# A change to a kernel

A Trainium2 kernel in raw Bass. Each change is traced through the code before it is run; then its result is given, and at the end why.

## The inputs

The reference program's inputs, by name, type and shape:

~~~text
L0_attn_x: float32 [4, 1024, 128]
L0_attn_ln_g: float32 [128]
L0_attn_ln_b: float32 [128]
L0_attn_Wq: float32 [128, 128]
L0_attn_bq: float32 [128]
L0_attn_Wk: float32 [128, 128]
L0_attn_bk: float32 [128]
L0_attn_Wv: float32 [128, 128]
L0_attn_bv: float32 [128]
L0_ffn_g_shared: float32 [128]
L0_ffn_W1_s: float32 [2, 128, 512]
L0_ffn_b1_s: float32 [2, 512]
L0_ffn_W2_s: float32 [2, 512, 128]
L0_ffn_b2_s: float32 [2, 128]
L0_ffn_g_routed: float32 [128]
L0_ffn_W1_r: float32 [8, 128, 512]
L0_ffn_b1_r: float32 [8, 512]
L0_ffn_W2_r: float32 [8, 512, 128]
L0_ffn_b2_r: float32 [8, 128]
L0_ffn_centroids: float32 [128, 8]
~~~

## The kernel

This version passes the check below. Parts that the changes do not touch are left out, as marked.

~~~python
import math
import struct
from contextlib import ExitStack
import concourse.bass as bass
from concourse import mybir
F32 = mybir.dt.float32
F32R = mybir.dt.float32r
BF16 = mybir.dt.bfloat16
ALU = mybir.AluOpType
ACT = mybir.ActivationFunctionType
AX = mybir.AxisListType
P = 128
B, T, D = 4, 1024, 128
H, DH = 16, 8
TILES = T // P
HALF = 512
EPS = 1e-5
EPS_RMS = 1.1920929e-07
SCALE = 1.0 / math.sqrt(DH)
HEADS = B * H
PARTS = 3
STACK = PARTS * PARTS * DH
BIAS = STACK
TWO_ONES = struct.unpack("f", struct.pack("I", 0x3F803F80))[0]
SLOTS = 4
VCOLS = 32
QUARTER = T // 4
E_SHARED, E_ROUTED, TOPK = 2, 8, 2
EXPERTS = E_SHARED + E_ROUTED
HID = 512
HCH = HID // P
GROUP = 512
GROUPS = B * T // GROUP
GTILES = GROUP // P
def after(eng, sem, count):
    if not isinstance(count, int) or count > 0:
        eng.wait_ge(sem, count)
# ... lines 38 to 58 left out
RING = [("half", n) for n in range(8)] + [("rows", 0)] + [("half", n) for n in range(8, 12)] + [("turn", 0)] + \
# ... lines 60 to 70 left out
def transformer_block(nc, x, ln_g, ln_b, Wq, bq, Wk, bk, Wv, bv, g_shared, W1_s, b1_s, W2_s, b2_s,
                      g_routed, W1_r, b1_r, W2_r, b2_r, centroids, out):
    ctx = ExitStack()
    with ctx:
        top = [nc.sbuf_base + 31 & ~31]
        def sb(name, shape, dt, at=None):
            size = int(np_size(shape[1:])) * (2 if dt == BF16 else 4)
            offset = top[0] if at is None else at
            if at is None:
                top[0] += (size + 31) // 32 * 32
            return nc.alloc_sbuf_tensor_at(name, shape, dt, offset=offset)
        def pb(name, shape=(P, HALF)):
            return ctx.enter_context(nc.psum_tensor(name, list(shape), F32))
        def sem(name):
            return ctx.enter_context(nc.semaphore(name))
        q_scr = nc.dram_tensor("q_scr", (B, H, PARTS, DH, T), BF16, kind="Internal").ap()
        k_scr = nc.dram_tensor("k_scr", (B, H, PARTS, DH, T), BF16, kind="Internal").ap()
        x_res = sb("x_res", [P, B * TILES, D], F32)
        ident = sb("ident", [P, P], F32)
        identb = sb("identb", [P, P], BF16)
        cols = sb("cols", [P, 4], F32)
        base_loop = top[0]
        y_all = sb("y_all", [P, HEADS, TILES, DH], F32)
        v_all = sb("v_all", [P, HEADS, TILES, DH], F32)
        qs = [sb(f"qs{i}", [P, T], BF16) for i in range(SLOTS)]
        ks = [sb(f"ks{i}", [P, T], BF16) for i in range(SLOTS)]
        base_probs = top[0]
# ... lines 98 to 102 left out
        zeros = sb("zeros", [P, TILES], F32)
        mrest = sb("mrest", [P, TILES], F32)
        mrows = [sb(f"mrows{i}", [PARTS * TILES, P], BF16) for i in range(2)]
        o_sb = sb("o_sb", [P, QUARTER], F32)
        rsum = sb("rsum", [P, 2, 4], F32)
        w1_high = sb("w1_high", [P, EXPERTS, HID], F32R)
        w1_raw = sb("w1_raw", [P, EXPERTS, HID], F32)
        w1_low = sb("w1_low", [P, EXPERTS, HID], F32R, at=top[0] - EXPERTS * HID * 4)
        w2_high = sb("w2_high", [P, EXPERTS, HCH, D], F32R)
        w2_raw = sb("w2_raw", [P, EXPERTS, HCH, D], F32)
        w2_low = sb("w2_low", [P, EXPERTS, HCH, D], F32R, at=top[0] - EXPERTS * HID * 4)
        g_cols = sb("g_cols", [P, 2], F32)
        b_rows = sb("b_rows", [EXPERTS * (HCH + 1), P], F32)
        b_cols = sb("b_cols", [P, EXPERTS * (HCH + 1)], F32)
# ... lines 117 to 127 stand in the diff
        hid = sb("hid", [P, 2, HCH, GROUP], F32, at=at)
        hid_low = sb("hid_low", [P, 2, HCH, GROUP], F32R, at=at); at += 2 * HID * 16
        hid_high = sb("hid_high", [P, 2, HCH, GROUP], F32R, at=at); at += 2 * HID * 16
        r_tok = sb("r_tok", [P, GTILES, D], F32, at=at); at += GTILES * D * 4
        rT = sb("rT", [P, GROUP], F32, at=at); at += GROUP * 4
        gT = sb("gT", [E_ROUTED, GROUP], F32, at=at); at += GROUP * 4
        route = sb("route", [P, 8, GTILES, E_ROUTED], F32, at=at); at += 8 * GTILES * E_ROUTED * 4
        pairs = sb("pairs", [P, 3, GTILES, E_ROUTED, E_ROUTED], F32, at=at); at += 3 * GTILES * E_ROUTED ** 2 * 4
        assert at <= base_probs
# ... lines 137 to 153 stand in the diff
        turn_ps = s1[RING.index(("turn", 0)) % 3][:, 0:2 * P]
        def ring_bank(g, n):
            if isinstance(g, int) and g < 2:
                return (g * HALVES + n) % 3
            return RING.index(("half", n)) % 3
# ... lines 159 to 179 stand in the diff
        parts_out = [sem(f"parts_out{i}") for i in range(2)]
        qk_in = [sem(f"qk_in{i}") for i in range(SLOTS)]
        bias_in = [sem(f"bias_in{i}") for i in range(SLOTS)]
        s1_full = sem("s1_full")
        half_done = sem("half_done")
        max_done = sem("max_done")
# ... lines 186 to 197 left out
        w_in = [sem(f"w_in{i}") for i in range(4)]
        ffn_in = sem("ffn_in")
        w_scaled = sem("w_scaled")
        w_high = sem("w_high")
# ... lines 202 to 207 left out
        bn3_done = sem("bn3_done")
        ln3_step = sem("ln3_step")
        ln3_root = sem("ln3_root")
# ... lines 211 to 224 left out
        gate_here = [sem(f"gate_here{i}") for i in range(E_ROUTED)]
# ... lines 226 to 231 left out
        acc_step = sem("acc_step")
        acc_turned = sem("acc_turned")
# ... lines 234 to 261 stand in the diff
            sp.dma_start(b_rows[EXPERTS * HCH:EXPERTS * HCH + E_SHARED, :], b2_s).then_inc(ffn_in, 16)
            sp.dma_start(b_rows[EXPERTS * HCH + E_SHARED:, :], b2_r).then_inc(ffn_in, 16)
# ... lines 264 to 276 stand in the diff
                if not exists(g):
                    return
                after(sp, s2_full, HALVES * (g - SLOTS + 1))
                for i in range(PARTS):
                    rows = slice(i * PARTS * DH, (i + 1) * PARTS * DH)
                    src = q_heads[g, i, :, :].unsqueeze(0).to_broadcast([PARTS, DH, T])
                    sp.dma_start(qs[u][rows, :], src).then_inc(qk_in[u], 16)
                src = k_heads[g, :, :].unsqueeze(0).to_broadcast([PARTS, PARTS * DH, T])
                sp.dma_start(ks[u][0:STACK, :], src).then_inc(qk_in[u], 16)
            def bias_rows(g, u):
                if not exists(g):
                    return
# ... lines 289 to 297 stand in the diff
                bias_rows(g + 1, (u + 1) % SLOTS)
            over_heads(sp, head)
            gates_by_group = gates_scr.rearrange("e (g n) -> g e n", g=GROUPS)
            out_by_group = out.rearrange("b (g t p) d -> (b g) p t d", p=P, t=GTILES)
            def spread_gates(group):
                sp.wait_ge(gT_ready, group + 1)
                sp.dma_start(gates_by_group[group, :, :], gT[:, :]).then_inc(gates_out, 16)
                sp.wait_ge(gates_out, 16 * (group + 1))
# ... lines 306 to 311 left out
            with sp.Fori(0, GROUPS - 1) as group:
                spread_gates(group + 1)
                sp.wait_ge(group_done, group + 1)
# ... lines 315 to 317 left out
            sp.wait_ge(group_done, GROUPS)
            sp.dma_start(out_by_group[GROUPS - 1, :, :, :], x_res[:, (GROUPS - 1) * GTILES:, :]).then_inc(stored, 16)
            sp.wait_ge(stored, 16 * GROUPS)
        @block.gpsimd
        def _(pool):
            nc.gpsimd.memset(ident[:], 0.0).then_inc(ident0, 1)
            nc.gpsimd.memset(identb[:], 0.0).then_inc(ident0, 1)
            pool.wait_ge(ident0, 2)
# ... lines 326 to 336 stand in the diff
                                    pattern=[[1, E_ROUTED], [-1, E_ROUTED]], channel_multiplier=0
                                    ).then_inc(before_ready, 1)
            pool.wait_ge(ffn_in, 16 * 7)
# ... lines 340 to 354 stand in the diff
                if not exists(g):
                    return
                after(pool, pv_done, 4 * (g - 1))
                nc.gpsimd.tensor_copy(vst[u % 2][:, :, 0:DH], v_all[:, g, :, :]).then_inc(vst_ready, 1)
            def split_max(g, u):
# ... lines 360 to 364 left out
                nc.gpsimd.tensor_tensor(mparts[i][:, 0, :], negmax[i][:], zeros[:], ALU.add).then_inc(split_step, 1)
# ... lines 366 to 369 left out
                nc.gpsimd.tensor_tensor(mparts[i][:, 1, :], mrest[:], zeros[:], ALU.add).then_inc(split_step, 1)
# ... lines 371 to 373 left out
            pool.wait_ge(v_ready, 2 * B)
# ... lines 375 to 382 left out
            def add_result(group, e):
                if e < E_SHARED:
                    return
                pool.wait_ge(y_read, group * (E_ROUTED + 1) + e - E_SHARED + 2)
                nc.gpsimd.tensor_tensor(acc[:], acc[:], gated[:], ALU.add).then_inc(acc_step, 1)
# ... lines 388 to 417 stand in the diff
                act.wait_ge(pv_done, 4 * (g + 1))
                after(act, t_full, g)
                nc.scalar.copy(o_sb[:], o_ps[:, 0:QUARTER]).then_inc(o_copied, 1)
            def head(g, u):
                for c in range(TILES):
                    if c == 3:
                        copy_o(g - 1)
                    after(act, pv_done, 4 * (g - 1) + c // 2 + 1)
                    for half in range(2):
                        n = 2 * c + half
                        act.wait_ge(s2_full, HALVES * g + n + 1)
                        nc.scalar.activation(probs[:, c, half * HALF:(half + 1) * HALF], s2[n % 4][:, :], ACT.Exp,
# ... lines 430 to 437 stand in the diff
            nc.scalar.copy(b_cols[:], bank[0][:, 0:EXPERTS * (HCH + 1)]).then_inc(b_cols_ready, 1)
            copy_o(HEADS - 1)
            roots3(0, 1)
            def take_rows(n):
# ... lines 442 to 444 left out
                nc.scalar.copy(rT[:, :], t_ps[:, :]).then_inc(rT_ready, 1)
# ... lines 446 to 448 left out
            def exp_scores(n):
                act.wait_ge(route_step, ROUTE_STEPS * n + 1)
                nc.scalar.activation(route[:, 1, :, :], route[:, 0, :, :], ACT.Exp, scale=-1.0).then_inc(score_exp, 1)
            def take_gates(n):
                act.wait_ge(gt_full, n + 1)
                after(act, gates_out, 16 * n)
                nc.scalar.copy(gT[:, :], t_ps[0:E_ROUTED, :]).then_inc(gT_ready, 1)
            take_rows(0)
            exp_scores(0)
            def up(group, e):
                step = group * EXPERTS + e
                for k in range(HCH + 1):
                    if k == 0 and e == 7 and has_next(group):
                        exp_scores(group + 1)
                    if k < HCH:
                        act.wait_ge(up_full, HCH * step + k + 1)
                        if k == 0:
                            after(act, down_done, step - 1)
                        nc.scalar.activation(hid[:, e % 2, k, :], up_ps[k][:, :], ACT.Gelu,
                                             bias=b_cols[:, e * HCH + k:e * HCH + k + 1]).then_inc(gelu_done, 1)
                    if k > 0:
                        act.wait_ge(gelu_done, HCH * step + k)
                        nc.scalar.copy(hid_high[:, e % 2, k - 1, :], hid[:, e % 2, k - 1, :]).then_inc(high_done, 1)
# ... lines 472 to 478 left out
                    take_gates(group + 1)
            act.wait_ge(x1_done, B)
# ... lines 481 to 559 stand in the diff
                if n == 0:
                    after(dve, split_done, g - 1)
# ... lines 562 to 573 left out
            def normalise_out(g):
# ... lines 575 to 578 left out
                nc.vector.reciprocal(rsum[:, :, :].unsqueeze(3), o[:, :, :, DH:DH + 1]).then_inc(rsum_done, 1)
# ... lines 580 to 587 left out
            def head(g, u):
                for kind, n in RING:
                    if kind == "half":
                        half_max(g + 2, u, n)
                    elif kind == "rows":
                        copy_rows(g + 1, u + 1)
                    else:
# ... lines 595 to 638 stand in the diff
                    for b in range(2):
                        residual(b)
                        statistics(b)
# ... lines 642 to 653 stand in the diff
                wide = [P, GTILES, D]
                factor = lambda i: small_groups[:, n, i, :].unsqueeze(2).to_broadcast(wide)
                xg = x_groups[:, n, :, :]
                V.tensor_tensor(r_tok[:, :, :], xg, factor(3), ALU.mult).then_inc(scale_step, 1)
                V.tensor_tensor(xg, xg, factor(1), ALU.mult).then_inc(scale_step, 1)
                dve.wait_ge(scale_step, 2 * n + 1)
                V.tensor_tensor(r_tok[:, :, :], r_tok[:, :, :], factor(5), ALU.add).then_inc(r_ready, 1)
                dve.wait_ge(scale_step, 2 * n + 2)
                V.tensor_tensor(xg, xg, factor(0), ALU.add).then_inc(x_sum_ready, 1)
            def split_rows(n):
                dve.wait_ge(rT_high_ready, n + 1)
                groups = [r[:, :].rearrange("p (g n) -> p g n", n=GROUP)[:, n, :] for r in (rT_low, rT_high)]
                V.tensor_tensor(groups[0], rT[:, :], groups[1].bitcast(F32), ALU.subtract).then_inc(rT_split, 1)
            rt = lambda i: route[:, i, :, :]
            def take_scores(n):
                dve.wait_ge(score_full, n + 1)
                V.tensor_tensor(rt(0), score_ps, small_groups[:, n, 9, :].unsqueeze(2).to_broadcast([P, GTILES, E_ROUTED]),
                                ALU.mult).then_inc(route_step, 1)
            def gates(n):
                steps = [ROUTE_STEPS * n + 1]
                def rlink(ins):
                    steps[0] = steps[0] + 1
                    ins.then_inc(route_step, 1)
# ... lines 677 to 702 left out
            def low(group, e):
                step = group * EXPERTS + e
                for k in range(HCH):
                    dve.wait_ge(high_done, HCH * step + k + 1)
                    V.tensor_tensor(hid_low[:, e % 2, k, :], hid[:, e % 2, k, :], hid_high[:, e % 2, k, :].bitcast(F32),
                                    ALU.subtract).then_inc(low_done, 1)
# ... lines 709 to 712 left out
                if has_next(group):
# ... lines 714 to 719 left out
                    elif e == 7:
                        gates(group + 1)
                if is_first(group):
                    if e == 0:
# ... lines 724 to 732 stand in the diff
                bank = max(e - E_SHARED + 1, 0) % 3
                dve.wait_ge(down_done, EXPERTS * group + e + 1)
                if e == 1:
                    after(dve, acc_turned, group)
# ... lines 737 to 744 left out
            def finish(group):
# ... lines 746 to 750 left out
                V.tensor_tensor(xg, t_ps[:, :], xg, ALU.add).then_inc(group_done, 1)
            over_groups(dve, low)
            gather(GROUPS - 1, EXPERTS - 1)
            finish(GROUPS - 1)
# ... lines 755 to 787 stand in the diff
                    if place < 0 and not (isinstance(g, int) and g <= 0):
                        g, place = g - 1, place + len(RING)
                    last = result(g, place) if place >= 0 else result(-1, place + len(RING))
                    if last is not None:
# ... lines 792 to 799 left out
            def scores(g, u, n):
                if not exists(g):
                    return
                if n == 0:
                    pe.wait_ge(qk_in[u], 16 * (g - u + SLOTS))
# ... lines 805 to 818 left out
            def weigh(g, u, k):
# ... lines 820 to 825 left out
                for c in (2 * k, 2 * k + 1):
                    for j in range(4):
                        last = mm(o_ps[32 * j:32 * j + VCOLS, 0:QUARTER], vst[u % 2][:, c, :],
                                  probs[:, c, j * QUARTER:(j + 1) * QUARTER], start=(c == 0), stop=(c == TILES - 1))
                last.then_inc(pv_done, 1)
# ... lines 831 to 840 left out
            def turn(g):
# ... lines 842 to 844 left out
                bank_free(g + 1, RING.index(("turn", 0)))
# ... lines 846 to 852 stand in the diff
                    scores(g, g, n)
            rows_of_max(0, 0)
            def head(g, u):
                ahead = (u + 2) % SLOTS
# ... lines 857 to 872 left out
            nc.tensor.transpose(bank[0][:, 0:rows], b_rows[:, :], ident[0:rows, 0:rows]).then_inc(bias_turned, 1)
# ... lines 874 to 878 left out
            def turn_rows(n):
                pe.wait_ge(r_ready, n + 1)
                for t in range(GTILES):
                    last = nc.tensor.transpose(t_ps[:, t * P:(t + 1) * P], r_tok[:, t, :], ident[:])
                last.then_inc(rt_full, 1)
            def route_rows(n):
                pe.wait_ge(rT_ready, n + 1)
                for t in range(GTILES):
                    last = mm(score_ps[:, t, :], rT[:, t * P:(t + 1) * P], cent[:, :], start=True, stop=True)
                last.then_inc(score_full, 1)
            def turn_gates(n):
                pe.wait_ge(gates_ready, n + 1)
                for t in range(GTILES):
                    last = nc.tensor.transpose(t_ps[0:E_ROUTED, t * P:(t + 1) * P], route[:, 2, t, :], ident[:])
# ... lines 893 to 898 left out
            def step(group, e):
                number = group * EXPERTS + e
                if e == 0:
                    pe.wait_ge(rT_split, group + 1)
                for k in range(HCH):
                    after(pe, gelu_done, HCH * (number - 1) + k + 1)
                    ks_ = slice(k * P, (k + 1) * P)
                    high, low = w1_high[:, e, ks_], w1_low[:, e, ks_]
# ... lines 907 to 926 left out
            def down(group, e):
                if isinstance(group, int) and group < 0:
                    return
                number = group * EXPERTS + e
# ... lines 931 to 934 left out
                for k in range(HCH):
                    pe.wait_ge(low_done, HCH * number + k + 1)
                    high, low = w2_high[:, e, k, :], w2_low[:, e, k, :]
# ... lines 938 to 940 left out
                    last = mm(y_ps[index % 3], low, hid_high[:, e % 2, k, :], start=False, stop=final)
                last.then_inc(down_done, 1)
            def turn_acc(group):
# ... lines 944 to 950 left out
                for t in range(GTILES):
                    last = nc.tensor.transpose(t_ps[:, t * P:(t + 1) * P], acc[:, t * P:(t + 1) * P], ident[:])
# ... lines 953 to 979 left out
~~~

## The check

Each version is built for the chip and then run in the instruction-level simulator with its race detector on. The run must end, and the outputs must be finite and agree with the reference within bounds. A version can fail by a data race, a semaphore race, a deadlock, NaN or inf, wrong values, a read of memory that it has not written, or a refusal by the build. The simulator fills memory that was never written with NaN and refuses most reads of bytes that still belong to an earlier tile.

## Change 1, to the kernel above

~~~diff
--- before.py
+++ after.py
@@ -117,11 +117,12 @@
         b2_shared = sb("b2_shared", [P, 1], F32)
         cent = sb("cent", [P, E_ROUTED], F32)
         before = sb("before", [P, E_ROUTED, E_ROUTED], F32)
+        gates_at = top[0]
         gate_in = sb("gate_in", [P, E_ROUTED, GROUP], F32)
         acc = sb("acc", [P, GROUP], F32)
         gated = sb("gated", [P, GROUP], F32)
-        stats3 = sb("stats3", [P, B * TILES, 6], F32)
-        small3 = sb("small3", [P, 12, B * TILES], F32)
+        stats = sb("stats", [P, B * TILES, 6], F32)
+        small = sb("small", [P, 12, B * TILES], F32)
         rT_high = sb("rT_high", [P, B * T], F32R, at=base_probs)
         rT_low = sb("rT_low", [P, B * T], F32R, at=base_probs + B * T * 4)
         at = base_loop
@@ -137,17 +138,17 @@
         at = base_probs
         wqkv = sb("wqkv", [P, 3, D], F32, at=at); at += 3 * D * 4
         bv_all = sb("bv_all", [P, D], F32, at=at); at += D * 4
-        xn = sb("xn", [P, TILES, D], F32, at=at); at += TILES * D * 4
-        xnT = sb("xnT", [P, T], F32, at=at); at += T * 4
-        proj = sb("proj", [P, 2, HALF], F32, at=at); at += 2 * HALF * 4
+        xn = sb("xn", [P, 2, TILES, D], F32, at=at); at += 2 * TILES * D * 4
         rest = sb("rest", [P, 2, HALF], F32, at=at); at += 2 * HALF * 4
-        parts = sb("parts", [P, 2, PARTS, T], BF16, at=at); at += 2 * PARTS * T * 2
-        stats = sb("stats", [P, TILES, 6], F32, at=at); at += TILES * 6 * 4
-        small = sb("small", [P, 12, TILES], F32, at=at); at += 12 * TILES * 4
-        assert at <= base_probs + TILES * T * 4
+        part_size = PARTS * T * 2
+        xnT = sb("xnT", [P, 2, T], F32, at=gates_at)
+        parts = [[sb(f"parts{j}{i}", [P, PARTS, T], BF16, at=at + (2 * j + i) * part_size if (j, i) != (1, 1) else
+                     gates_at + 2 * T * 4) for i in range(2)] for j in range(2)]
+        assert at + 3 * part_size <= base_probs + TILES * T * 4
         gates_scr = nc.dram_tensor("gates_scr", (E_ROUTED, B * T), F32, kind="Internal").ap()
         bank = [pb(f"bank{i}") for i in range(8)]
         s1, s2 = bank[0:3], bank[3:7]
+        qk_ps = [bank[i][:, :] for i in (2, 3, 6, 7)]
         o_ps = bank[7]
         t_ps = bank[7]
         rows_ps = s1[RING.index(("rows", 0)) % 3][0:PARTS * TILES, 0:P // 2].bitcast(BF16)
@@ -159,21 +160,24 @@
         up_ps = [b[:, :] for b in bank[0:4]]
         score_ps = t_ps[:, 0:GTILES * E_ROUTED].rearrange("p (t e) -> p t e", e=E_ROUTED)
         y_ps = [b[:, :] for b in bank[4:7]]
-        x_in = sem("x_in")
+        x_in = [sem(f"x_in{b}") for b in range(B)]
         consts_in = sem("consts_in")
         ident0 = sem("ident0")
         ident_ready = sem("ident_ready")
         pads_ready = sem("pads_ready")
         vst_padded = sem("vst_padded")
+        warm = sem("warm")
         bn_done = sem("bn_done")
         ln_step = sem("ln_step")
         ln_root = sem("ln_root")
-        xn_ready = sem("xn_ready")
+        xn_dve = sem("xn_dve")
+        xn_act = sem("xn_act")
         xt_full = sem("xt_full")
         xnT_ready = sem("xnT_ready")
         qk_full = sem("qk_full")
-        proj_ready = sem("proj_ready")
-        part_step = sem("part_step")
+        part0_done = sem("part0_done")
+        rest_done = sem("rest_done")
+        part1_done = sem("part1_done")
         parts_ready = sem("parts_ready")
         v_full = sem("v_full")
         v_ready = sem("v_ready")
@@ -234,28 +238,21 @@
         group_done = sem("group_done")
         stored = sem("stored")
         block = ctx.enter_context(nc.Block())
-        LN_STEPS = 12
-        LN3_STEPS = 11
+        LN_STEPS = 11
         ROUTE_STEPS = 10
         N_CONSTS = 8
         @block.sync
         def _(sp):
+            x_tiles = x.rearrange("b (t p) d -> b p t d", p=P)
+            sp.dma_start(x_res[:, 0:TILES, :], x_tiles[0]).then_inc(x_in[0], 16)
             for i, v in enumerate((ln_g, ln_b, bq, bk)):
                 sp.dma_start(cols[:, i:i + 1], v.rearrange("(p a) -> p a", a=1)).then_inc(consts_in, 16)
             for i, w in enumerate((Wq, Wk, Wv)):
                 sp.dma_start(wqkv[:, i, :], w).then_inc(consts_in, 16)
             sp.dma_start(bv_all[:, :], bv.rearrange("(a n) -> a n", a=1).to_broadcast([P, D])
                          ).then_inc(consts_in, 16)
-            x_tiles = x.rearrange("b (t p) d -> b p t d", p=P)
-            for b in range(B):
-                after(sp, x_in, 16 * b)
-                sp.dma_start(x_res[:, b * TILES:(b + 1) * TILES, :], x_tiles[b]).then_inc(x_in, 16)
-            for i, (w, lo, n) in enumerate(((W1_s, 0, E_SHARED), (W1_r, E_SHARED, E_ROUTED))):
-                sp.dma_start(w1_raw[:, lo:lo + n, :], w.rearrange("e p n -> p e n")).then_inc(w_in[i], 16)
-            for i, (w, lo, n) in enumerate(((W2_s, 0, E_SHARED), (W2_r, E_SHARED, E_ROUTED))):
-                for e in range(n):
-                    sp.dma_start(w2_raw[:, lo + e, :, :], w[e].rearrange("(k p) n -> p k n", p=P)
-                                 ).then_inc(w_in[2 + i], 16)
+            for b in range(1, B):
+                sp.dma_start(x_res[:, b * TILES:(b + 1) * TILES, :], x_tiles[b]).then_inc(x_in[b], 16)
             sp.dma_start(b_rows[0:E_SHARED * HCH, :], b1_s.rearrange("e (k p) -> (e k) p", p=P)).then_inc(ffn_in, 16)
             sp.dma_start(b_rows[E_SHARED * HCH:EXPERTS * HCH, :], b1_r.rearrange("e (k p) -> (e k) p", p=P)
                          ).then_inc(ffn_in, 16)
@@ -264,13 +261,17 @@
             sp.dma_start(g_cols[:, 0:1], g_shared.rearrange("(p a) -> p a", a=1)).then_inc(ffn_in, 16)
             sp.dma_start(g_cols[:, 1:2], g_routed.rearrange("(p a) -> p a", a=1)).then_inc(ffn_in, 16)
             sp.dma_start(cent[:, :], centroids).then_inc(ffn_in, 16)
-            with sp.Fori(0, B) as b:
+            for i, (w, lo, n) in enumerate(((W1_s, 0, E_SHARED), (W1_r, E_SHARED, E_ROUTED))):
+                sp.dma_start(w1_raw[:, lo:lo + n, :], w.rearrange("e p n -> p e n")).then_inc(w_in[i], 16)
+            for i, (w, lo, n) in enumerate(((W2_s, 0, E_SHARED), (W2_r, E_SHARED, E_ROUTED))):
+                for e in range(n):
+                    sp.dma_start(w2_raw[:, lo + e, :, :], w[e].rearrange("(k p) n -> p k n", p=P)
+                                 ).then_inc(w_in[2 + i], 16)
+            def store_parts(b):
                 for i, scr in enumerate((q_scr, k_scr)):
                     sp.wait_ge(parts_ready, 4 * b + 2 * i + 2)
                     for part in range(PARTS):
-                        sp.dma_start(scr[b, :, part, :, :], parts[:, i, part, :]).then_inc(parts_out[i], 16)
-            for i in range(2):
-                sp.wait_ge(parts_out[i], 16 * PARTS * B)
+                        sp.dma_start(scr[b, :, part, :, :], parts[b % 2][i][:, part, :]).then_inc(parts_out[i], 16)
             q_heads = q_scr.rearrange("b h i d n -> (b h) i d n")
             k_heads = k_scr.rearrange("b h i d n -> (b h) (i d) n")
             def load(g, u):
@@ -289,9 +290,16 @@
                 sp.wait_ge(mrows_copied, g + 1)
                 sp.dma_start(qs[u][BIAS:BIAS + PARTS, :].rearrange("i (t n) -> i t n", n=P),
                              mrows[u % 2][:, :]).then_inc(bias_in[u], 16)
+            store_parts(0)
             sp.wait_ge(pads_ready, 1)
+            for i in range(2):
+                sp.wait_ge(parts_out[i], 16 * PARTS)
             for g in range(SLOTS - 1):
                 load(g, g)
+            for b in range(1, B):
+                store_parts(b)
+            for i in range(2):
+                sp.wait_ge(parts_out[i], 16 * PARTS * B)
             bias_rows(0, 0)
             def head(g, u):
                 load(g + SLOTS - 1, (u + SLOTS - 1) % SLOTS)
@@ -326,11 +334,15 @@
             for m in (ident, identb):
                 nc.gpsimd.affine_select(out=m[:], in_=m[:], compare_op=ALU.not_equal, fill=1.0, base=0,
                                         pattern=[[-1, P]], channel_multiplier=1).then_inc(ident_ready, 1)
-            nc.gpsimd.memset(zeros[:], 0.0)
+            nc.gpsimd.memset(zeros[:], 0.0).then_inc(warm, 1)
             for i in range(2):
                 nc.gpsimd.memset(vst[i][:, :, DH + 1:], 0.0)
                 last = nc.gpsimd.memset(vst[i][:, :, DH:DH + 1], 1.0)
             last.then_inc(vst_padded, 1)
+            for u in range(SLOTS):
+                nc.gpsimd.memset(qs[u][:, :].bitcast(F32), 0.0)
+                last = nc.gpsimd.memset(ks[u][:, :].bitcast(F32), TWO_ONES)
+            last.then_inc(pads_ready, 1)
             nc.gpsimd.memset(before[:], 1.0).then_inc(before_set, 1)
             pool.wait_ge(before_set, 1)
             nc.gpsimd.affine_select(out=before[:], in_=before[:], compare_op=ALU.is_gt, fill=0.0, base=0,
@@ -340,15 +352,15 @@
             for i, (lo, n) in enumerate(((0, E_SHARED), (E_SHARED, E_ROUTED))):
                 raw, high, low = (w[:, lo:lo + n, :] for w in (w1_raw, w1_high, w1_low))
                 pool.wait_ge(w_in[i], 16)
+                nc.gpsimd.tensor_scalar(high, raw, g_cols[:, i:i + 1], 1.0, ALU.mult, ALU.mult).then_inc(w_high, 1)
+                pool.wait_ge(w_high, i + 1)
                 nc.gpsimd.tensor_scalar(raw, raw, g_cols[:, i:i + 1], 1.0, ALU.mult, ALU.mult).then_inc(w_scaled, 1)
                 pool.wait_ge(w_scaled, i + 1)
-                nc.gpsimd.tensor_copy(high, raw).then_inc(w_high, 1)
-                pool.wait_ge(w_high, i + 1)
                 nc.gpsimd.tensor_tensor(low, raw, high.bitcast(F32), ALU.subtract).then_inc(w_ready, 1)
             for i, (lo, n) in enumerate(((0, E_SHARED), (E_SHARED, E_ROUTED))):
                 raw, high, low = (w[:, lo:lo + n, :, :] for w in (w2_raw, w2_high, w2_low))
                 pool.wait_ge(w_in[2 + i], 16 * n)
-                nc.gpsimd.tensor_copy(high, raw).then_inc(w_high, 1)
+                nc.gpsimd.tensor_scalar(high, raw, 1.0, 1.0, ALU.mult, ALU.mult).then_inc(w_high, 1)
                 pool.wait_ge(w_high, i + 3)
                 nc.gpsimd.tensor_tensor(low, raw, high.bitcast(F32), ALU.subtract).then_inc(w_ready, 1)
             def stage_v(g, u):
@@ -388,30 +400,60 @@
             over_groups(pool, add_result)
         @block.scalar
         def _(act):
-            def roots(b):
-                for i in range(2):
-                    act.wait_ge(ln_step, LN_STEPS * b + (4 if i == 0 else 8))
-                    nc.scalar.activation(small[:, 8 + i, :], small[:, 6 + i, :], ACT.Sqrt).then_inc(ln_root, 1)
+            def roots(part, i):
+                tiles = (slice(0, TILES), slice(TILES, B * TILES))[part]
+                act.wait_ge(ln_step, LN_STEPS * part + 4 * i + 4)
+                nc.scalar.activation(small[:, 8 + i, tiles], small[:, 6 + i, tiles], ACT.Sqrt).then_inc(ln_root, 1)
+            def scale(b):
+                if b >= B:
+                    return
+                act.wait_ge(ln_step, LN_STEPS * (1 if b == 0 else 2))
+                after(act, xt_full, 2 * (b - 1))
+                for t in range(TILES // 2, TILES):
+                    last = nc.scalar.activation(xn[:, b % 2, t, :], x_res[:, b * TILES + t, :], ACT.Identity,
+                                                bias=small[:, 5, b * TILES + t:b * TILES + t + 1],
+                                                scale=small[:, 3, b * TILES + t:b * TILES + t + 1])
+                last.then_inc(xn_act, 1)
             def evacuate(b):
+                if b >= B:
+                    return
                 for half in range(2):
                     act.wait_ge(xt_full, 2 * b + half + 1)
-                    if half == 0:
-                        after(act, v_full, 2 * b)
-                    nc.scalar.activation(xnT[:, half * HALF:(half + 1) * HALF], bank[half][:, :],
+                    after(act, v_full, 2 * (b - 1))
+                    nc.scalar.activation(xnT[:, b % 2, half * HALF:(half + 1) * HALF], bank[half][:, :],
                                          ACT.Identity, bias=cols[:, 1:2], scale=cols[:, 0:1]).then_inc(xnT_ready, 1)
-                for n in range(4):
-                    act.wait_ge(qk_full, 4 * b + n + 1)
-                    after(act, parts_ready, 4 * b + n - 1)
-                    nc.scalar.activation(proj[:, n % 2, :], bank[2 + n % 2][:, :], ACT.Identity,
-                                         bias=cols[:, 2 + n // 2:3 + n // 2]).then_inc(proj_ready, 1)
+            def part0(b, n):
+                i, half = n // 2, n % 2
+                act.wait_ge(qk_full, 4 * b + n + 1)
+                after(act, parts_out[i], 16 * PARTS * (b - 1))
+                nc.scalar.activation(parts[b % 2][i][:, 0, half * HALF:(half + 1) * HALF], qk_ps[n], ACT.Identity,
+                                     bias=cols[:, 2 + i:3 + i]).then_inc(part0_done, 1)
+            def part1(b, n):
+                i, half = n // 2, n % 2
+                act.wait_ge(rest_done, 4 * b + n + 1)
+                nc.scalar.copy(parts[b % 2][i][:, 1, half * HALF:(half + 1) * HALF], rest[:, n % 2, :]
+                               ).then_inc(part1_done, 1)
+            act.wait_ge(warm, 1)
+            nc.scalar.activation(o_sb[:, 0:TILES], zeros[:], ACT.Sqrt)
+            roots(0, 0)
+            roots(0, 1)
+            scale(0)
             act.wait_ge(consts_in, 16 * N_CONSTS)
-            roots(0)
-            roots(1)
             evacuate(0)
-            with act.Fori(1, B - 1) as b:
-                roots(b + 1)
-                evacuate(b)
-            evacuate(B - 1)
+            roots(1, 0)
+            roots(1, 1)
+            scale(1)
+            for b in range(B):
+                part0(b, 0)
+                part0(b, 1)
+                part1(b, 0)
+                part0(b, 2)
+                part1(b, 1)
+                part0(b, 3)
+                part1(b, 2)
+                evacuate(b + 1)
+                part1(b, 3)
+                scale(b + 2)
             def copy_o(g):
                 if not exists(g):
                     return
@@ -430,8 +472,8 @@
                                              scale=SCALE).then_inc(exp_done, 1)
             def roots3(part, i):
                 tiles = (slice(0, (B - 1) * TILES), slice((B - 1) * TILES, B * TILES))[part]
-                act.wait_ge(ln3_step, LN3_STEPS * part + 4 * i + 4)
-                nc.scalar.activation(small3[:, 8 + i, tiles], small3[:, 6 + i, tiles], ACT.Sqrt).then_inc(ln3_root, 1)
+                act.wait_ge(ln3_step, LN_STEPS * part + 4 * i + 4)
+                nc.scalar.activation(small[:, 8 + i, tiles], small[:, 6 + i, tiles], ACT.Sqrt).then_inc(ln3_root, 1)
             over_heads(act, head)
             roots3(0, 0)
             act.wait_ge(bias_turned, 1)
@@ -481,79 +523,95 @@
             over_groups(act, up)
         @block.vector
         def _(dve):
-            def normalise(b):
-                count = [LN_STEPS * b]
-                def link(ins):
-                    count[0] = count[0] + 1
-                    ins.then_inc(ln_step, 1)
-                    dve.wait_ge(ln_step, count[0])
-                dve.wait_ge(x_in, 16 * (b + 1))
-                nc.vector.memset(small[:, 0, 0:1], 0.0)
-                for t in range(TILES):
-                    last = nc.vector.bn_stats(stats[:, t, :], x_res[:, b * TILES + t, :])
-                last.then_inc(bn_done, 1)
-                dve.wait_ge(bn_done, b + 1)
-                me, m2e, mo, m2o = (stats[:, :, i] for i in (1, 2, 4, 5))
-                V = nc.vector
-                s = lambda i: small[:, i, :]
-                link(V.tensor_tensor(s(0), me, mo, ALU.subtract))
-                V.tensor_tensor(s(2), me, mo, ALU.add)
-                V.tensor_tensor(s(3), m2e, m2o, ALU.add)
-                link(V.scalar_tensor_tensor(s(1), s(0), D / 4.0, s(0), ALU.mult, ALU.mult))
-                link(V.tensor_tensor(s(4), s(3), s(1), ALU.add))
-                link(V.tensor_scalar(s(6), s(4), 1.0 / D, EPS, ALU.mult, ALU.add))
-                dve.wait_ge(ln_root, 2 * b + 1)
-                link(V.reciprocal(s(10), s(8)))
-                link(V.tensor_tensor(s(0), s(10), s(10), ALU.mult))
-                link(V.scalar_tensor_tensor(s(1), s(4), 1.0 / D, s(0), ALU.mult, ALU.mult))
-                link(V.tensor_scalar(s(7), s(1), 1.0, EPS, ALU.mult, ALU.add))
-                dve.wait_ge(ln_root, 2 * b + 2)
-                link(V.reciprocal(s(11), s(9)))
-                link(V.tensor_tensor(s(3), s(10), s(11), ALU.mult))
-                link(V.scalar_tensor_tensor(s(5), s(2), -0.5, s(3), ALU.mult, ALU.mult))
-                link(V.tensor_copy(s(0), s(5)))
-                after(dve, xt_full, 2 * b)
-                for t in range(TILES):
-                    last = V.tensor_scalar(xn[:, t, :], x_res[:, b * TILES + t, :], small[:, 3, t:t + 1],
-                                           small[:, 5, t:t + 1], ALU.mult, ALU.add)
-                last.then_inc(xn_ready, 1)
-            def split(b):
-                for n in range(4):
-                    i, half = n // 2, n % 2
-                    cs = slice(half * HALF, (half + 1) * HALF)
-                    dve.wait_ge(proj_ready, 4 * b + n + 1)
-                    if half == 0:
-                        after(dve, parts_out[i], 16 * PARTS * b)
-                    nc.vector.tensor_copy(parts[:, i, 0, cs], proj[:, half, :]).then_inc(part_step, 1)
-                    dve.wait_ge(part_step, 12 * b + 3 * n + 1)
-                    nc.vector.tensor_tensor(rest[:, half, :], proj[:, half, :], parts[:, i, 0, cs], ALU.subtract
-                                            ).then_inc(part_step, 1)
-                    dve.wait_ge(part_step, 12 * b + 3 * n + 2)
-                    nc.vector.tensor_copy(parts[:, i, 1, cs], rest[:, half, :]).then_inc(part_step, 1)
-                    dve.wait_ge(part_step, 12 * b + 3 * n + 3)
-                    nc.vector.tensor_tensor(parts[:, i, 2, cs], rest[:, half, :], parts[:, i, 1, cs], ALU.subtract
-                                            ).then_inc(parts_ready, 1)
-                for half in range(2):
-                    dve.wait_ge(v_full, 2 * b + half + 1)
-                    for tt in range(4):
-                        t = 4 * half + tt
-                        last = nc.vector.tensor_tensor(
-                            v_all[:, :, t, :].rearrange("p (b h) d -> p b h d", b=B)[:, b, :, :],
-                            bank[4 + half][:, tt * P:(tt + 1) * P].rearrange("p (h d) -> p h d", d=DH),
-                            bv_all[:, :].rearrange("p (h d) -> p h d", d=DH), ALU.add)
-                    last.then_inc(v_ready, 1)
-            for u in range(SLOTS):
-                nc.vector.memset(qs[u][64:P, :].bitcast(F32), 0.0)
-                last = nc.vector.memset(ks[u][64:P, :].bitcast(F32), TWO_ONES)
-            last.then_inc(pads_ready, 1)
+            V = nc.vector
+            def bn(b, done):
+                for t in range(b * TILES, (b + 1) * TILES):
+                    last = V.bn_stats(stats[:, t, :], x_res[:, t, :])
+                last.then_inc(done, 1)
+            def norms(tiles, step, count, root, roots, eps, stage):
+                s = lambda i: small[:, i, tiles]
+                me, m2e, mo, m2o = (stats[:, tiles, i] for i in (1, 2, 4, 5))
+                def link(ins, number):
+                    ins.then_inc(step, 1)
+                    dve.wait_ge(step, count + number)
+                if stage == 0:
+                    V.tensor_tensor(s(2), me, mo, ALU.add)
+                    V.tensor_tensor(s(3), m2e, m2o, ALU.add)
+                    link(V.tensor_tensor(s(0), me, mo, ALU.subtract), 1)
+                    link(V.scalar_tensor_tensor(s(1), s(0), D / 4.0, s(0), ALU.mult, ALU.mult), 2)
+                    link(V.tensor_tensor(s(4), s(3), s(1), ALU.add), 3)
+                    link(V.tensor_scalar(s(6), s(4), 1.0 / D, EPS, ALU.mult, ALU.add), 4)
+                elif stage == 1:
+                    dve.wait_ge(root, roots + 1)
+                    link(V.reciprocal(s(10), s(8)), 5)
+                    link(V.tensor_tensor(s(0), s(10), s(10), ALU.mult), 6)
+                    link(V.scalar_tensor_tensor(s(1), s(4), 1.0 / D, s(0), ALU.mult, ALU.mult), 7)
+                    link(V.tensor_scalar(s(7), s(1), 1.0, eps, ALU.mult, ALU.add), 8)
+                    V.tensor_scalar(s(1), s(10), 1.0, 1.0, ALU.mult, ALU.add)
+                    V.scalar_tensor_tensor(s(0), s(2), -0.5, s(10), ALU.mult, ALU.mult)
+                else:
+                    dve.wait_ge(root, roots + 2)
+                    link(V.reciprocal(s(11), s(9)), 9)
+                    link(V.tensor_tensor(s(3), s(10), s(11), ALU.mult), 10)
+                    link(V.scalar_tensor_tensor(s(5), s(2), -0.5, s(3), ALU.mult, ALU.mult), 11)
+            def scale(b):
+                if b >= B:
+                    return
+                after(dve, xt_full, 2 * (b - 1))
+                for t in range(TILES // 2):
+                    last = V.tensor_scalar(xn[:, b % 2, t, :], x_res[:, b * TILES + t, :],
+                                           small[:, 3, b * TILES + t:b * TILES + t + 1],
+                                           small[:, 5, b * TILES + t:b * TILES + t + 1], ALU.mult, ALU.add)
+                last.then_inc(xn_dve, 1)
+            def remainder(b, n):
+                i, half = n // 2, n % 2
+                dve.wait_ge(part0_done, 4 * b + n + 1)
+                after(dve, parts_ready, 4 * b + n - 1)
+                V.scalar_tensor_tensor(rest[:, n % 2, :], qk_ps[n], cols[:, 2 + i:3 + i],
+                                       parts[b % 2][i][:, 0, half * HALF:(half + 1) * HALF], ALU.add, ALU.subtract
+                                       ).then_inc(rest_done, 1)
+            def part2(b, n):
+                i, half = n // 2, n % 2
+                cs = slice(half * HALF, (half + 1) * HALF)
+                dve.wait_ge(part1_done, 4 * b + n + 1)
+                V.tensor_tensor(parts[b % 2][i][:, 2, cs], rest[:, n % 2, :], parts[b % 2][i][:, 1, cs], ALU.subtract
+                                ).then_inc(parts_ready, 1)
+            def take_v(b, half):
+                dve.wait_ge(v_full, 2 * b + half + 1)
+                shape = [P, TILES // 2, H, DH]
+                V.tensor_tensor(v_all[:, b * H:(b + 1) * H, 4 * half:4 * half + 4, :].rearrange("p h t d -> p t h d"),
+                                bank[4 + half][:, :].rearrange("p (t h d) -> p t h d", h=H, d=DH),
+                                bv_all[:, :].rearrange("p (h d) -> p h d", d=DH).unsqueeze(1).to_broadcast(shape),
+                                ALU.add).then_inc(v_ready, 1)
+            def norms1(part, stage):
+                norms((slice(0, TILES), slice(TILES, B * TILES))[part], ln_step, LN_STEPS * part, ln_root, 2 * part,
+                      EPS, stage)
+            dve.wait_ge(x_in[0], 16)
+            bn(0, bn_done)
+            dve.wait_ge(bn_done, 1)
+            for stage in range(3):
+                norms1(0, stage)
+            scale(0)
+            for b in range(1, B):
+                dve.wait_ge(x_in[b], 16)
+                bn(b, bn_done)
+            dve.wait_ge(bn_done, B)
+            for stage in range(3):
+                norms1(1, stage)
+            scale(1)
             dve.wait_ge(consts_in, 16 * N_CONSTS)
-            normalise(0)
-            normalise(1)
-            split(0)
-            with dve.Fori(1, B - 1) as b:
-                normalise(b + 1)
-                split(b)
-            split(B - 1)
+            for b in range(B):
+                remainder(b, 0)
+                remainder(b, 1)
+                part2(b, 0)
+                remainder(b, 2)
+                part2(b, 1)
+                remainder(b, 3)
+                part2(b, 2)
+                take_v(b, 0)
+                part2(b, 3)
+                take_v(b, 1)
+                scale(b + 2)
             def half_max(g, u, n):
                 if not exists(g):
                     return
@@ -595,44 +653,18 @@
                         normalise_out(g - 1)
             x_batches = x_res[:, :, :].rearrange("p (b t) d -> p b t d", b=B)
             y_batches = y_all[:, :, :, :].rearrange("p (b h) t d -> p b t h d", b=B)
-            V = nc.vector
             def residual(b):
                 dve.wait_ge(norm_done, H * (b + 1))
                 xb = x_batches[:, b, :, :].rearrange("p t (h d) -> p t h d", d=DH)
                 V.tensor_tensor(xb, xb, y_batches[:, b, :, :, :], ALU.add).then_inc(x1_done, 1)
             def statistics(b):
                 dve.wait_ge(x1_done, b + 1)
-                for t in range(b * TILES, (b + 1) * TILES):
-                    last = V.bn_stats(stats3[:, t, :], x_res[:, t, :])
-                last.then_inc(bn3_done, 1)
-            def norms(part, stage):
-                tiles = (slice(0, (B - 1) * TILES), slice((B - 1) * TILES, B * TILES))[part]
-                s = lambda i: small3[:, i, tiles]
-                me, m2e, mo, m2o = (stats3[:, tiles, i] for i in (1, 2, 4, 5))
-                def link(ins, number):
-                    ins.then_inc(ln3_step, 1)
-                    dve.wait_ge(ln3_step, LN3_STEPS * part + number)
+                bn(b, bn3_done)
+            def norms3(part, stage):
                 if stage == 0:
                     dve.wait_ge(bn3_done, B - 1 + part)
-                    V.tensor_tensor(s(2), me, mo, ALU.add)
-                    V.tensor_tensor(s(3), m2e, m2o, ALU.add)
-                    link(V.tensor_tensor(s(0), me, mo, ALU.subtract), 1)
-                    link(V.scalar_tensor_tensor(s(1), s(0), D / 4.0, s(0), ALU.mult, ALU.mult), 2)
-                    link(V.tensor_tensor(s(4), s(3), s(1), ALU.add), 3)
-                    link(V.tensor_scalar(s(6), s(4), 1.0 / D, EPS, ALU.mult, ALU.add), 4)
-                elif stage == 1:
-                    dve.wait_ge(ln3_root, 2 * part + 1)
-                    link(V.reciprocal(s(10), s(8)), 5)
-                    link(V.tensor_tensor(s(0), s(10), s(10), ALU.mult), 6)
-                    link(V.scalar_tensor_tensor(s(1), s(4), 1.0 / D, s(0), ALU.mult, ALU.mult), 7)
-                    link(V.tensor_scalar(s(7), s(1), 1.0, EPS_RMS, ALU.mult, ALU.add), 8)
-                    V.tensor_scalar(s(1), s(10), 1.0, 1.0, ALU.mult, ALU.add)
-                    V.scalar_tensor_tensor(s(0), s(2), -0.5, s(10), ALU.mult, ALU.mult)
-                else:
-                    dve.wait_ge(ln3_root, 2 * part + 2)
-                    link(V.reciprocal(s(11), s(9)), 9)
-                    link(V.tensor_tensor(s(3), s(10), s(11), ALU.mult), 10)
-                    link(V.scalar_tensor_tensor(s(5), s(2), -0.5, s(3), ALU.mult, ALU.mult), 11)
+                norms((slice(0, (B - 1) * TILES), slice((B - 1) * TILES, B * TILES))[part], ln3_step, LN_STEPS * part,
+                      ln3_root, 2 * part, EPS_RMS, stage)
             def last_quad(g, u):
                 head(g, u)
                 if isinstance(g, int) and g == HEADS - 2:
@@ -642,12 +674,12 @@
                 if isinstance(g, int) and g == HEADS - 1:
                     residual(2)
                     statistics(2)
-                    norms(0, 0)
+                    norms3(0, 0)
             over_heads(dve, last_quad)
-            norms(0, 1)
+            norms3(0, 1)
             normalise_out(HEADS - 1)
-            norms(0, 2)
-            small_groups = small3[:, :, :].rearrange("p i (g t) -> p g i t", g=GROUPS)
+            norms3(0, 2)
+            small_groups = small[:, :, :].rearrange("p i (g t) -> p g i t", g=GROUPS)
             x_groups = x_res[:, :, :].rearrange("p (g t) d -> p g t d", g=GROUPS)
             def scale_rows(n):
                 after(dve, rt_full, n)
@@ -724,9 +756,9 @@
                         gates(0)
                     elif e == 3:
                         statistics(B - 1)
-                        norms(1, 0)
+                        norms3(1, 0)
                     elif e in (5, 6):
-                        norms(1, e - 4)
+                        norms3(1, e - 4)
             def gather(group, e):
                 if isinstance(group, int) and group < 0 or e == 0:
                     return
@@ -755,33 +787,41 @@
         @block.tensor
         def _(pe):
             mm = nc.tensor.matmul
-            def project(b):
-                pe.wait_ge(xn_ready, b + 1)
-                after(pe, xnT_ready, 2 * b)
+            def turn_x(b):
+                if b >= B:
+                    return
+                pe.wait_ge(xn_dve, b + 1)
                 for half in range(2):
+                    if half == 1:
+                        pe.wait_ge(xn_act, b + 1)
+                    after(pe, xnT_ready, 2 * b + half - 1)
                     for tt in range(4):
-                        t = 4 * half + tt
-                        last = nc.tensor.transpose(bank[half][:, tt * P:(tt + 1) * P], xn[:, t, :], ident[:])
+                        last = nc.tensor.transpose(bank[half][:, tt * P:(tt + 1) * P], xn[:, b % 2, 4 * half + tt, :],
+                                                   ident[:])
                     last.then_inc(xt_full, 1)
+            def project_qk(b):
                 for n in range(4):
                     i, half = n // 2, n % 2
                     if n < 2:
                         pe.wait_ge(xnT_ready, 2 * b + half + 1)
-                    after(pe, proj_ready, 4 * b + n - 1)
-                    mm(bank[2 + half][:, :], wqkv[:, i, :], xnT[:, half * HALF:(half + 1) * HALF],
+                    after(pe, rest_done, 4 * (b - 1) + n + 1)
+                    mm(qk_ps[n], wqkv[:, i, :], xnT[:, b % 2, half * HALF:(half + 1) * HALF],
                        start=True, stop=True).then_inc(qk_full, 1)
+            def project_v(b):
                 for half in range(2):
-                    after(pe, v_ready, 2 * b - 1 + half)
+                    after(pe, v_ready, 2 * (b - 1) + half + 1)
                     for tt in range(4):
                         t = 4 * half + tt
-                        last = mm(bank[4 + half][:, tt * P:(tt + 1) * P], xnT[:, t * P:(t + 1) * P], wqkv[:, 2, :],
-                                  start=True, stop=True)
+                        last = mm(bank[4 + half][:, tt * P:(tt + 1) * P], xnT[:, b % 2, t * P:(t + 1) * P],
+                                  wqkv[:, 2, :], start=True, stop=True)
                     last.then_inc(v_full, 1)
             pe.wait_ge(ident_ready, 2)
+            turn_x(0)
             pe.wait_ge(consts_in, 16 * N_CONSTS)
-            project(0)
-            with pe.Fori(1, B) as b:
-                project(b)
+            for b in range(B):
+                project_qk(b)
+                turn_x(b + 1)
+                project_v(b)
             def bank_free(g, place):
                 while True:
                     place -= 3
@@ -846,7 +886,7 @@
                 for s in range(2):
                     last = nc.tensor.transpose(turn_ps[:, s * P:(s + 1) * P], o_sb[:, s * P:(s + 1) * P], ident[:])
                 last.then_inc(t_full, 1)
-            pe.wait_ge(proj_ready, 4 * B)
+            pe.wait_ge(rest_done, 4 * B)
             pe.wait_ge(v_ready, 2 * B)
             for g in range(2):
                 for n in range(HALVES):
~~~

### Trace

1. Hunks in order.
- Allocation: `stats`/`small` now serve both norms. `xn`, `xnT` and `parts` get two slots. `xnT` and `parts11` move to `gates_at`.
- `qk_ps` is banks 2, 3, 6, 7.
- Semaphores: `x_in` one per batch; new `warm`, `xn_dve`, `xn_act`, `part0_done`, `rest_done`, `part1_done`.
- SP: x first, weights later, `store_parts(b)` unrolled, and head loads start after batch 0.
- Pool: `pads_ready` memsets move here; W1 scaling is reordered.
- ACT and DVE: norm, scale, split and evacuation are shared out.
- LN3 uses a common `norms`.
- PE: `turn_x`, `project_qk`, `project_v`, and the exit wait on `rest_done`.

2. Space. From `base_probs`: 1536 + 512 + 8192 + 4096 = 14336. Three parts of 3*1024*2 = 6144 add 18432, giving 32768, exactly TILES*T*4, so the assert holds. Offsets 2j+i are 0, 1, 2. At `gates_at`, `xnT` takes 8192 and `parts11` 6144, ending at 14336 inside the 16384 bytes of `gate_in`. `gate_in` is filled only in the FFN.

3. Norm counts. Each part makes 11 `ln_step` increments. ACT `roots` waits 4, 8, 15, 19; `ln_root` reaches 1, 2, 3, 4, and DVE waits exactly those. `scale` on ACT waits 11 for b=0 and 22 otherwise. Stage 1's added writes of `s(1)` and `s(0)` follow link 8, which waited out their readers. For LN1 they are unused; `s(3)` and `s(5)` hold the right factors. The later LN3 overwrite of `small` comes long after `xn_act`, through PE and the attention chain.

4. Is anything read unwritten? ACT's warm-up reads `zeros` after `warm` and writes `o_sb`, which ACT later overwrites in `copy_o`. `cols` is read after `consts_in`. `g_cols` is covered by `ffn_in`. The pads now cover all rows of `qs`/`ks`, and SP waits `pads_ready` before any load. Pool cores run their own shares in order, so the last memset's completion covers the earlier ones.

5. W1. `high` is raw*g; the in-place scaling waits `w_high >= i+1`, then `low` waits `w_scaled`. W2 waits i+3. Values and counts agree.

6. Double buffers. `scale(2)` waits `xt_full >= 2`, which frees `xn[0]`. `evacuate(2)` waits `v_full >= 2`, so `project_v(0)` has finished with `xnT[0]`. `turn_x(1)` half 0 waits `xnT_ready >= 1`, half 1 waits 2: banks 0 and 1 are evacuated. `project_qk(1)` n=0 waits `rest_done >= 1`, after both ACT and DVE have read bank 2. `remainder(b,n)` waits `parts_ready >= 4b+n-1`, so `rest[n%2]` is released by `part2(b,n-2)`. All close.

7. Could it hang? In trip b=0 PE does `project_qk(0)`, then `turn_x(1)`, which needs `xn_dve` and `xn_act` of 2; both `scale(1)` calls precede the ACT and DVE loops. `take_v(0,0)` needs `project_v(0)`, next on PE. ACT `evacuate(1)` needs `turn_x(1)`. For b=3 `part0` needs `parts_out >= 96`, issued by `store_parts(1)`, which depends only on earlier DMAs and pads. No cycle.

8. Operands. `remainder` is a DVE op with one PSUM tensor, a `[P,1]` scalar and one SBUF tensor: one PSUM input, which the Trainium skill's PSUM page permits. `take_v` has three free dims and one PSUM input. ACT reading PSUM into bf16 SBUF is legal.

9. Now `parts_out`. The old code had DVE wait `16 * PARTS * b` on `parts_out[i]` before refilling the single buffer's part i, so batch b's stores on `parts_out[i]` were issued only when those of b-1 on it had all landed. The new writer line is `after(act, parts_out[i], 16 * PARTS * (b - 1))`, one batch looser. Question: can increments of two batches be in flight while a wait names a count between them?

10. Trip by hand, i=0. `store_parts(0)` issues 3 DMAs, total 48, and SP waits 48 on both semaphores before `store_parts(1)`. So ACT's b=2 wait of 48 can be met only by batch 0. Then SP runs `for b in range(1, B): store_parts(b)` with no wait on `parts_out` between trips. `store_parts(2)` waits only `parts_ready >= 10`. That count comes from `part2(2,1)`, whose chain goes back to `part0(2,0)` and `part0(2,1)`, which waited `parts_out[0] >= 48`, batch 0 alone. Nothing there waits for batch 1's stores from `parts[1][0]`.

11. So batch 1's three DMAs (48 to 96) and batch 2's three (96 to 144) can be outstanding together on `parts_out[0]`. ACT's `part0(3,0)` waits `>= 96`, meaning batch 1 has finished reading `parts[1][0]`. Early engine completions of batch 2 may fill that count while a batch 1 DMA still reads. The Trainium skill's DMA page describes this: two DMAs in flight sharing one semaphore can pass a wait before the earlier one lands, and completion is not FIFO per issuing engine. Does another path close it? SP's later `sp.wait_ge(parts_out[i], 16 * PARTS * B)` is after the loop; the head loads precede it; PE and DVE never wait on `parts_out`. It stays open for i=0, and i=1 is the same with `parts_ready >= 12`.

12. The consequence would also be a write-after-read on `parts[1][0]`, but that follows from the ambiguous wait. `x_in` was split per batch, which keeps those waits unambiguous; `parts_out` is split only by q/k.

13. Remaining alias: `probs` over `parts`. `bias_rows(0,0)` follows SP's wait for 192, and `s2` needs the bias rows; that PE wait is left out, so this is not settled in print. Head loads 0..2 use batch 0 heads, stored before SP's wait of 48; later heads follow the wait of 192. PE's exit on `rest_done >= 16` and `v_ready >= 8` clears banks 2 to 7.

14. Weighing: counts, space and order agree elsewhere. The fault is ACT's wait for 96 on `parts_out[i]` at b=3, which batch 2's unordered increments can meet. The order-sensitive detector should report a semaphore race in the projection phase, ahead of any data race on `parts[1]`. The remaining doubt is whether DMA completions on SP's queue are treated as ordered. The forecast is a semaphore race.

Verdict before the run: it fails with a semaphore race (chance of passing: 21 in 100).

### Result

The version failed with a semaphore race.

~~~text
SemaphoreRace: Activation (I-895) waits for semaphore $124 parts_out0 >= 96, which can be met by SP (I-172) (incremented it to 64), SP (I-173) (incremented it to 80), SP (I-174) (incremented it to 96) and also by SP (I-174) (incremented it to 96), SP (I-180) (incremented it to 112), SP (I-181) (incremented it to 128): on hardware the wait may pass after either.
~~~

## Trying a fix

Steps 10 and 11 found it. I-895 is `part0(3, 0)` waiting for 96 on `parts_out0`; I-172 to I-174 are batch 1's stores, I-180 and I-181 batch 2's. SP must therefore drain each batch on both semaphores before issuing the next.

~~~diff
--- before.py
+++ after.py
@@ -299,6 +299,6 @@
             for b in range(1, B):
                 store_parts(b)
-            for i in range(2):
-                sp.wait_ge(parts_out[i], 16 * PARTS * B)
+                for i in range(2):
+                    sp.wait_ge(parts_out[i], 16 * PARTS * (b + 1))
             bias_rows(0, 0)
             def head(g, u):
~~~

Batch 2's increments now follow SP's waits for 96, so they are ordered after all that ACT's wait counts; `parts_out[1]` gains the same. The last trip still waits for 192. Batch 1's stores need only `parts_ready` 6 and 8, so no cycle forms. No space or total changes. The remaining risk is a second fault that the first hid, such as the reuse of `base_probs` by `probs`, whose waits are partly left out. Chance of passing: 85 in 100.

The patched version passed the check.

The run confirms that SP's drains remove the race, and no fault hidden by it appeared; the patched version was not run on a chip. The patch cures the fault but adds more order than needed: batch 2's q stores also wait for batch 1's k stores, and stores of two batches no longer overlap. "SP must therefore drain" is too strong: one semaphore per slot of `parts` would also do. "need only `parts_ready` 6 and 8" omits SP's waits for 48 and `pads_ready`.

## Why change 1 failed

The deciding rule is on the Trainium skill's DMA page: two DMAs in flight on one semaphore can pass a wait early. In the earlier kernel `after(dve, parts_out[i], 16 * PARTS * b)` stood before each refill of part i of the one buffer, so the earlier stores on `parts_out[i]` had landed before the next batch's on it could be issued. On a chip ACT could overwrite `parts[1][0]` while a batch 1 store still reads it (not run).

The trace in hindsight. The forecast was right, and by the reported cause. Steps 10 and 11 decided it.

Step 7 is false where it says `store_parts(1)` "depends only on earlier DMAs and pads": it also waits for `parts_ready` 6 and 8. Its finding of no cycle stands, since those counts come from batch 1's `part2`.

The result settles step 14's doubt: the checker does not treat these DMA completions on SP's queue as ordered. Step 13 left the alias of `probs` over `parts` open because PE's wait is not printed; the patched version keeps that layout and draws no complaint in the simulator. The overwrite in step 12 goes with the repair.

To carry over. When a DMA source buffer becomes double-buffered and its refill wait is loosened by one batch, check whether stores from both slots can be in flight on one semaphore; if so, a mid-stream count no longer says which slot is free.
